# A change to a kernel

A Trainium2 kernel in Tile. Each change is traced through the code before it is run; then its result is given, and at the end why.

## The inputs

From the reference program:

~~~python
kernel_name = 'mk_adj_resnorm_d2_adj_512_1a5dda'
def setup_inputs(seed: int = 0):
    np.random.seed(seed)
    _w = jnp.asarray
    def _rec_inputs():
        import jax
        import jax.numpy as jnp
        _gk = jax.random.key(seed)
        x = 7.22e-05 + 1 * jax.random.normal(jax.random.fold_in(_gk, 1), (128, 128, 512), jnp.float32)
        _w = (1.0 + jnp.arange(128, dtype=jnp.float32)) ** -0.5
        _w = _w / _w.mean()
        _pij = jnp.clip(0.03125 * _w[:, None] * _w[None, :], 0.0, 1.0)
        _a = jax.random.uniform(jax.random.fold_in(_gk, 2), (128, 128, 128)) < _pij
        adj = _a.astype(jnp.int32)
        return x, adj
    x, adj = _rec_inputs()
    def _L0_gnn_setup():
        import jax, jax.numpy as jnp
        import numpy as np
        EMBED_DIM = 512
        N_HEADS = 8
        HEAD_DIM = EMBED_DIM // N_HEADS
        NEG_INF = -1000000000.0
        key = jax.random.key(seed)
        ks = jax.random.split(key, 10)
        bs, n_agents = (64, 256)
        inputs = jax.random.normal(ks[0], (bs, n_agents, EMBED_DIM), dtype=jnp.float32)
        adj = jax.random.randint(ks[1], (bs, n_agents, n_agents), 0, 2, dtype=jnp.int32)
        s = 1.0 / np.sqrt(EMBED_DIM)
        Wq = jax.random.normal(ks[2], (EMBED_DIM, EMBED_DIM), dtype=jnp.float32) * s
        Wk = jax.random.normal(ks[3], (EMBED_DIM, EMBED_DIM), dtype=jnp.float32) * s
        Wv = jax.random.normal(ks[4], (EMBED_DIM, EMBED_DIM), dtype=jnp.float32) * s
        Wo = jax.random.normal(ks[5], (EMBED_DIM, EMBED_DIM), dtype=jnp.float32) * s
        bq = jnp.zeros((EMBED_DIM,), jnp.float32)
        bk = jnp.zeros((EMBED_DIM,), jnp.float32)
        bv = jnp.zeros((EMBED_DIM,), jnp.float32)
        bo = jnp.zeros((EMBED_DIM,), jnp.float32)
        return {'inputs': inputs, 'adj': adj, 'Wq': Wq, 'bq': bq, 'Wk': Wk, 'bk': bk, 'Wv': Wv, 'bv': bv, 'Wo': Wo, 'bo': bo}
    _L0_gnn_all = _L0_gnn_setup()
    _L0_gnn_in = {k: v for k, v in _L0_gnn_all.items() if k in ('Wq', 'bq', 'Wk', 'bk', 'Wv', 'bv', 'Wo', 'bo', )}
    del _L0_gnn_all
    def _L1_gnn_setup():
        import jax, jax.numpy as jnp
        import numpy as np
        ALPHA = 0.2
        MASK_VAL = -1000000000.0
        key = jax.random.key(seed)
        k1, k2, k3, k4 = jax.random.split(key, 4)
        B, N, F_in, F_out = (8, 2048, 512, 512)
        h = jax.random.normal(k1, (B, N, F_in), dtype=jnp.float32)
        adj = jax.random.randint(k2, (B, N, N), 0, 2, dtype=jnp.int32)
        def xavier(k, shape, gain=1.414):
            fan_in, fan_out = (shape[0], shape[1])
            bound = gain * np.sqrt(6.0 / (fan_in + fan_out))
            return jax.random.uniform(k, shape, jnp.float32, -bound, bound)
        W = xavier(k3, (F_in, F_out))
        a = xavier(k4, (2 * F_out, 1))
        return {'h': h, 'adj': adj, 'W': W, 'a': a}
    _L1_gnn_all = _L1_gnn_setup()
    _L1_gnn_in = {k: v for k, v in _L1_gnn_all.items() if k in ('W', 'a', )}
    del _L1_gnn_all
    return {
        "x": x,
        "adj": adj,
        "L0_gnn_Wq": _L0_gnn_in["Wq"],
        "L0_gnn_bq": _L0_gnn_in["bq"],
        "L0_gnn_Wk": _L0_gnn_in["Wk"],
        "L0_gnn_bk": _L0_gnn_in["bk"],
        "L0_gnn_Wv": _L0_gnn_in["Wv"],
        "L0_gnn_bv": _L0_gnn_in["bv"],
        "L0_gnn_Wo": _L0_gnn_in["Wo"],
        "L0_gnn_bo": _L0_gnn_in["bo"],
        "L1_gnn_W": _L1_gnn_in["W"],
        "L1_gnn_a": _L1_gnn_in["a"],
    }
~~~

## The kernel

This version passes the check below.

~~~python
from contextlib import ExitStack
import concourse.bass as bass
import concourse.tile as tile
from concourse import mybir
from concourse.masks import make_identity
from concourse._compat import with_exitstack
F32 = mybir.dt.float32
I32 = mybir.dt.int32
AF = mybir.ActivationFunctionType
ALU = mybir.AluOpType
AX = mybir.AxisListType
N_BATCH = 128
@with_exitstack
def tile_two_graph_layers(ctx: ExitStack, tc: tile.TileContext, x, adj, wq, bq, wk, bk, wv, bv, wo, bo, w, a, out,
                          n_batch=N_BATCH):
    nc = tc.nc
    P = 128
    D = x.shape[2]
    NC = D // P
    H = 8
    DH = D // H
    G = 4
    NG = n_batch // G
    NEG = -1.0e9
    EPS = 1e-5
    ALPHA = 0.2
    const = ctx.enter_context(tc.tile_pool(name="const", bufs=1))
    two = ctx.enter_context(tc.tile_pool(name="two", bufs=2))
    small = ctx.enter_context(tc.tile_pool(name="small", bufs=4))
    ps_big = ctx.enter_context(tc.tile_pool(name="ps_big", bufs=2, space=bass.MemoryType.PSUM))
    ps = ctx.enter_context(tc.tile_pool(name="ps", bufs=4, space=bass.MemoryType.PSUM))
    X, ADJ, MASK, XT, QT, KT, V, PR, PRT, OT, X1, EI, EJ, AT, RI, ATT, ZT = ({} for _ in range(17))
    def load(g):
        X[g] = two.tile([P, G, D], F32, tag="x", name=f"x_{g}", bufs=4)
        ADJ[g] = two.tile([P, G, P], I32, tag="adj", name=f"adj_{g}", bufs=4)
        b0 = g * G
        if g == 0:
            for i in range(G):
                nc.sync.dma_start(X[g][:, i, :], x[i])
        else:
            nc.sync.dma_start(X[g], x[b0:b0 + G].rearrange("b n d -> n b d"))
        nc.sync.dma_start(ADJ[g], adj[b0:b0 + G].rearrange("b n m -> n b m"))
    load(0)
    ident = const.tile([P, P], F32, tag="ident", name="ident")
    make_identity(nc, ident)
    half = const.tile([P, 1], F32, tag="half", name="half")
    nc.gpsimd.memset(half, -0.5)
    def load_weight(src, name, queue):
        t = const.tile([P, NC, D], F32, tag=name, name=name)
        for c in range(NC):
            queue.dma_start(t[:, c, :], src[c * P:(c + 1) * P, :])
        return t
    def per_partition(src, name):
        t = const.tile([P, NC], F32, tag=name, name=name)
        nc.gpsimd.dma_start(t, src.rearrange("(c p) -> p c", p=P))
        return t
    def on_all_partitions(src, offset, name):
        t = const.tile([P, D], F32, tag=name, name=name)
        nc.gpsimd.dma_start(t, bass.AP(tensor=src.tensor, offset=src.offset + offset, ap=[[0, P], [1, D]]))
        return t
    wq_sb = load_weight(wq, "wq", nc.scalar)
    wk_sb = load_weight(wk, "wk", nc.sync)
    wv_sb = load_weight(wv, "wv", nc.scalar)
    wo_sb = load_weight(wo, "wo", nc.sync)
    w_sb = load_weight(w, "w", nc.sync)
    bq_sb = per_partition(bq, "bq")
    bk_sb = per_partition(bk, "bk")
    bv_bc = on_all_partitions(bv, 0, "bv")
    bo_bc = on_all_partitions(bo, 0, "bo")
    qscale = 1.0 / DH ** 0.5
    bqs = const.tile([P, NC], F32, tag="bqs", name="bqs")
    nc.vector.tensor_scalar_mul(bqs, bq_sb, qscale)
    def layer_norm(dst, src, name):
        st = small.tile([P, nc.vector.BN_STATS_DIM], F32, tag="st", name=f"st_{name}")
        mv = small.tile([P, nc.vector.BN_AGGR_DIM], F32, tag="mv", name=f"mv_{name}")
        rstd = small.tile([P, 1], F32, tag="rstd", name=f"rstd_{name}")
        nc.vector.bn_stats(st, src)
        nc.vector.bn_aggr(mv, st)
        nc.gpsimd.tensor_scalar(rstd, mv[:, 1:2], EPS, None, op0=ALU.add)
        nc.gpsimd.tensor_tensor(rstd, rstd, half, op=ALU.pow)
        nc.vector.tensor_scalar(dst, src, mv[:, 0:1], rstd, op0=ALU.subtract, op1=ALU.mult)
    wa_bc = []
    def fold_a_into_w():
        for s in range(2):
            a_bc = two.tile([P, D], F32, tag="o", name=f"a_bc{s}")
            nc.gpsimd.dma_start(a_bc, bass.AP(tensor=a.tensor, offset=a.offset + s * D, ap=[[0, P], [1, D]]))
            wa = const.tile([P, NC], F32, tag=f"wa{s}", name=f"wa{s}")
            for c in range(NC):
                scr = two.tile([P, D], F32, tag="y", name=f"wa_scr{s}_{c}")
                nc.vector.scalar_tensor_tensor(scr, w_sb[:, c, :], 1.0, a_bc, op0=ALU.mult, op1=ALU.mult,
                                               accum_out=wa[:, c:c + 1])
            rep = two.tile([P, NC, P], F32, tag="scr", name=f"wa_rep{s}")
            nc.vector.tensor_copy(rep, wa.unsqueeze(2).to_broadcast([P, NC, P]))
            p = ps.tile([P, NC, P], F32, tag="ps", name=f"pwa{s}")
            for c in range(NC):
                nc.tensor.transpose(p[:, c, :], rep[:, c, :], ident)
            t = const.tile([P, D], F32, tag=f"wa_bc{s}", name=f"wa_bc{s}")
            nc.vector.tensor_copy(t, p.rearrange("p c k -> p (c k)"))
            wa_bc.append(t)
    def x_transpose(b):
        g, i = divmod(b, G)
        if i == 0:
            MASK[g] = two.tile([P, G, P], I32, tag="mask", name=f"mask_{g}", bufs=3)
            nc.vector.tensor_scalar(MASK[g], ADJ[g], 0.0, None, op0=ALU.is_gt)
            XT[g] = two.tile([P, NC, G, P], F32, tag="xT", name=f"xT_{g}")
        p = ps.tile([P, NC, P], F32, tag="ps", name=f"pxT_{b}")
        for c in range(NC):
            nc.tensor.transpose(p[:, c, :], X[g][:, i, c * P:(c + 1) * P], ident)
        nc.vector.tensor_copy(XT[g][:, :, i, :], p)
    def heads_on_partitions(g, f, store, w_t, bias, scale, name):
        if f == 0:
            store[g] = two.tile([P, NC, G, P], F32, tag=name, name=f"{name}_{g}")
        p = ps.tile([P, G, P], F32, tag="ps", name=f"p{name}_{g}_{f}")
        for c in range(NC):
            nc.tensor.matmul(p, w_t[:, c, f * P:(f + 1) * P], XT[g][:, c, :, :],
                             start=(c == 0), stop=(c == NC - 1))
        nc.scalar.activation(store[g][:, f, :, :], p, AF.Identity, bias=bias[:, f:f + 1], scale=scale)
    def values(b):
        g, i = divmod(b, G)
        p = ps.tile([P, D], F32, tag="ps", name=f"pv_{b}")
        for c in range(NC):
            nc.tensor.matmul(p, XT[g][:, c, i, :], wv_sb[:, c, :], start=(c == 0), stop=(c == NC - 1))
        V[b] = two.tile([P, D], F32, tag="v", name=f"v_{b}", bufs=6)
        nc.vector.tensor_add(V[b], p, bv_bc)
    def attention_weights(b):
        g, i = divmod(b, G)
        s = ps_big.tile([P, 2, H // 2, P], F32, tag="big", name=f"s_{b}")
        for hp in range(H // 2):
            for j in range(2):
                r = slice(j * DH, (j + 1) * DH)
                nc.tensor.matmul(s[:, j, hp, :], QT[g][r, hp, i, :], KT[g][r, hp, i, :], start=True, stop=True)
        pr = two.tile([P, H, P], F32, tag="pr", name=f"pr_{b}")
        nc.gpsimd.memset(pr, NEG)
        nc.vector.copy_predicated(pr, MASK[g][:, i, :].unsqueeze(1).to_broadcast([P, H, P]),
                                  s.rearrange("p j h k -> p (j h) k"))
        nmax = small.tile([P, H], F32, tag="nmax", name=f"nmax_{b}")
        nc.vector.tensor_reduce(nmax, pr, AX.X, ALU.max, negate=True)
        tot = small.tile([P, H], F32, tag="tot", name=f"tot_{b}")
        for h in range(H):
            nc.scalar.activation(pr[:, h, :], pr[:, h, :], AF.Exp, bias=nmax[:, h:h + 1], scale=1.0,
                                 accum_out=tot[:, h:h + 1])
        nc.vector.reciprocal(tot, tot)
        nc.gpsimd.tensor_tensor(pr, pr, tot.unsqueeze(2).to_broadcast([P, H, P]), op=ALU.mult)
        PR[b] = pr
    def attention_weights_t(b):
        pr = PR.pop(b)
        pT = ps_big.tile([P, 2, H // 2, P], F32, tag="big", name=f"ppT_{b}")
        for j in range(2):
            for hp in range(H // 2):
                nc.tensor.transpose(pT[:, j, hp, :], pr[:, j * (H // 2) + hp, :], ident)
        PRT[b] = two.tile([P, 2, H // 2, P], F32, tag="prT", name=f"prT_{b}")
        nc.scalar.copy(PRT[b], pT)
    def attention_values(b):
        prT, v = PRT.pop(b), V.pop(b)
        po = ps.tile([P, H // 2, P], F32, tag="ps", name=f"po_{b}")
        for hp in range(H // 2):
            for j in range(2):
                h = 2 * hp + j
                nc.tensor.matmul(po[j * DH:(j + 1) * DH, hp, :], v[:, h * DH:(h + 1) * DH], prT[:, j, hp, :],
                                 start=True, stop=True)
        OT[b] = two.tile([P, H // 2, P], F32, tag="oT", name=f"oT_{b}")
        nc.scalar.copy(OT[b], po)
    def attention_output(b):
        g, i = divmod(b, G)
        oT = OT.pop(b)
        py = ps.tile([P, D], F32, tag="ps", name=f"py_{b}")
        for c in range(NC):
            nc.tensor.matmul(py, oT[:, c, :], wo_sb[:, c, :], start=(c == 0), stop=(c == NC - 1))
        o = two.tile([P, D], F32, tag="o", name=f"o_{b}")
        nc.vector.tensor_add(o, py, bo_bc)
        nc.vector.scalar_tensor_tensor(o, o, 0.0, X[g][:, i, :], op0=ALU.max, op1=ALU.add)
        X1[b] = two.tile([P, D], F32, tag="x1", name=f"x1_{b}", bufs=4)
        layer_norm(X1[b], o, f"0_{b}")
        for s, store in ((1, EJ), (0, EI)):
            store[b] = small.tile([P, 1], F32, tag=f"e{s}", name=f"e{s}_{b}")
            scr = two.tile([P, D], F32, tag="scr", name=f"scr{s}_{b}")
            nc.vector.scalar_tensor_tensor(scr, X1[b], 1.0, wa_bc[s], op0=ALU.mult, op1=ALU.mult,
                                           accum_out=store[b])
    def graph_weights(b):
        g, i = divmod(b, G)
        pj = ps.tile([P, P], F32, tag="ps", name=f"pj_{b}")
        nc.tensor.transpose(pj, EJ.pop(b).to_broadcast([P, P]), ident)
        e = two.tile([P, P], F32, tag="e", name=f"e_{b}")
        nc.vector.tensor_scalar(e, pj, EI.pop(b), None, op0=ALU.add)
        nc.vector.scalar_tensor_tensor(e, e, ALPHA, e, op0=ALU.mult, op1=ALU.max)
        at = two.tile([P, P], F32, tag="at", name=f"at_{b}")
        nc.gpsimd.memset(at, NEG)
        nc.vector.copy_predicated(at, ADJ[g][:, i, :], e)
        nmax = small.tile([P, 1], F32, tag="nmax1", name=f"nmax1_{b}")
        nc.vector.tensor_reduce(nmax, at, AX.X, ALU.max, negate=True)
        tot = small.tile([P, 1], F32, tag="tot1", name=f"tot1_{b}")
        nc.scalar.activation(at, at, AF.Exp, bias=nmax, scale=1.0, accum_out=tot)
        RI[b] = small.tile([P, 1], F32, tag="ri", name=f"ri_{b}")
        nc.vector.reciprocal(RI[b], tot)
        AT[b] = at
    def graph_weights_t(b):
        p = ps.tile([P, P], F32, tag="ps", name=f"pat_{b}")
        nc.tensor.transpose(p, AT.pop(b), ident)
        ATT[b] = two.tile([P, P], F32, tag="attT", name=f"attT_{b}")
        nc.vector.tensor_copy(ATT[b], p)
    def graph_mix(b):
        attT = ATT.pop(b)
        p = ps.tile([P, NC, P], F32, tag="ps", name=f"pz_{b}")
        for c in range(NC):
            nc.tensor.matmul(p[:, c, :], X1[b][:, c * P:(c + 1) * P], attT, start=True, stop=True)
        ZT[b] = two.tile([P, NC, P], F32, tag="zT", name=f"zT_{b}")
        nc.scalar.copy(ZT[b], p)
    def graph_output(b):
        zT = ZT.pop(b)
        p = ps.tile([P, D], F32, tag="ps", name=f"ph_{b}")
        for c in range(NC):
            nc.tensor.matmul(p, zT[:, c, :], w_sb[:, c, :], start=(c == 0), stop=(c == NC - 1))
        r = RI.pop(b)
        t = two.tile([P, D], F32, tag="t", name=f"t_{b}")
        nc.scalar.activation(t, p, AF.Exp, scale=r)
        nc.gpsimd.tensor_scalar(t, t, 1.0, -1.0, op0=ALU.min, op1=ALU.add)
        y = two.tile([P, D], F32, tag="y", name=f"y_{b}")
        nc.vector.scalar_tensor_tensor(y, p, r, t, op0=ALU.mult, op1=ALU.max)
        nc.gpsimd.tensor_tensor(y, y, X1.pop(b), op=ALU.add)
        layer_norm(y, y, f"1_{b}")
        nc.sync.dma_start(out[b], y)
    def slot(t):
        def at(stage, b):
            if 0 <= b < n_batch:
                stage(b)
        i = t % G
        g = t // G + 1
        projecting = 0 <= g < NG
        if i == 0 and 0 < g + 2 < NG:
            load(g + 2)
        at(graph_output, t - 3)
        at(attention_weights, t)
        at(attention_weights_t, t - 1)
        at(x_transpose, t + 2 * G)
        at(graph_weights, t - 2)
        if projecting:
            heads_on_partitions(g, i, QT, wq_sb, bqs, qscale, "qT")
        at(attention_values, t - 1)
        if projecting:
            heads_on_partitions(g, i, KT, wk_sb, bk_sb, 1.0, "kT")
        at(graph_weights_t, t - 2)
        at(attention_output, t - 1)
        at(graph_mix, t - 2)
        if projecting:
            values(t + G)
    with tc.manual_schedule(engines={mybir.EngineType.PE}):
        for t in range(-2 * G, n_batch + 3):
            if t == -1:
                fold_a_into_w()
            slot(t)
_INS = ["x", "adj", "L0_gnn_Wq", "L0_gnn_bq", "L0_gnn_Wk", "L0_gnn_bk", "L0_gnn_Wv", "L0_gnn_bv", "L0_gnn_Wo",
        "L0_gnn_bo", "L1_gnn_W", "L1_gnn_a"]
def kernel(**inputs):
    import numpy as _np
    import concourse.bacc as _bacc
    from concourse.bass_utils import run_bass_kernel_spmd as _run
    nc = _bacc.Bacc("TRN2", target_bir_lowering=False, num_devices=1)
    arrays, args = {}, []
    for name in _INS:
        v = _np.ascontiguousarray(inputs[name])
        arrays[f"in_{name}_dram"] = v
        args.append(nc.dram_tensor(f"in_{name}_dram", v.shape, mybir.dt.from_np(v.dtype), kind="ExternalInput").ap())
    shape = arrays["in_x_dram"].shape
    args.append(nc.dram_tensor("out_0_dram", shape, F32, kind="ExternalOutput").ap())
    with tile.TileContext(nc) as tc:
        tile_two_graph_layers(tc, *args)
    r = _run(nc, [arrays], core_ids=[0])
    return r.results[0]["out_0_dram"]
~~~

## The check

Each version is built for the chip and then run in the instruction-level simulator with its race detector on. The run must end, and the outputs must be finite and agree with the reference within bounds. A version can fail by a data race, a semaphore race, a deadlock, NaN or inf, wrong values, a read of memory that it has not written, or a refusal by the build. The simulator fills memory that was never written with NaN and refuses most reads of bytes that still belong to an earlier tile. Tile gives a tile its slot at its first write; tiles of one tag take their slots in the order in which the code first writes them, while other ready work may be reordered; a deadlock over slots is found when the kernel is built.

## Change 1, to the kernel above

~~~diff
--- before.py
+++ after.py
@@ -19,235 +19,415 @@
     NC = D // P
     H = 8
     DH = D // H
-    G = 4
-    NG = n_batch // G
+    HALF = D // 2
+    n_pair = n_batch // 2
     NEG = -1.0e9
     EPS = 1e-5
     ALPHA = 0.2
     const = ctx.enter_context(tc.tile_pool(name="const", bufs=1))
-    two = ctx.enter_context(tc.tile_pool(name="two", bufs=2))
+    work = ctx.enter_context(tc.tile_pool(name="work", bufs=2))
     small = ctx.enter_context(tc.tile_pool(name="small", bufs=4))
-    ps_big = ctx.enter_context(tc.tile_pool(name="ps_big", bufs=2, space=bass.MemoryType.PSUM))
-    ps = ctx.enter_context(tc.tile_pool(name="ps", bufs=4, space=bass.MemoryType.PSUM))
-    X, ADJ, MASK, XT, QT, KT, V, PR, PRT, OT, X1, EI, EJ, AT, RI, ATT, ZT = ({} for _ in range(17))
-    def load(g):
-        X[g] = two.tile([P, G, D], F32, tag="x", name=f"x_{g}", bufs=4)
-        ADJ[g] = two.tile([P, G, P], I32, tag="adj", name=f"adj_{g}", bufs=4)
-        b0 = g * G
-        if g == 0:
-            for i in range(G):
-                nc.sync.dma_start(X[g][:, i, :], x[i])
-        else:
-            nc.sync.dma_start(X[g], x[b0:b0 + G].rearrange("b n d -> n b d"))
-        nc.sync.dma_start(ADJ[g], adj[b0:b0 + G].rearrange("b n m -> n b m"))
+    ps_att = ctx.enter_context(tc.tile_pool(name="ps_att", bufs=1, space=bass.MemoryType.PSUM))
+    ps_acc = ctx.enter_context(tc.tile_pool(name="ps_acc", bufs=1, space=bass.MemoryType.PSUM))
+    ps = ctx.enter_context(tc.tile_pool(name="ps", bufs=3, space=bass.MemoryType.PSUM))
+    order = [("s", 0, .9), ("qk", 0, 1.75), ("qk", 1, 1.75), ("s", 1, .9), ("qk", 2, 1.75), ("qk", 3, 1.75),
+             ("pj", 0, .11), ("pj", 1, .11), ("qk", 4, 1.75), ("ppT", 0, .9), ("qk", 5, 1.75), ("pat", 0, .11),
+             ("pat", 1, .11), ("po", 0, 1.2), ("qk", 6, 1.75), ("zT", 0, .88), ("zT", 1, .88), ("ppT", 1, .9),
+             ("v", 0, .86), ("v", 1, .86), ("v", 2, .86), ("po", 1, 1.2), ("v", 3, .86), ("v", 4, .86),
+             ("v", 5, .86), ("v", 6, .86)] + [("w", j, .86) for j in range(7)] + [("xT", 0, .45), ("xT", 1, .45)] + \
+            [("o", j, .86) for j in range(7)]
+    lag = dict(xT=-2, qk=-1, v=-1, s=0, ppT=0, po=0, o=0, pj=1, pat=1, zT=1, w=1)
+    ends, clock = {}, 0.0
+    for name, j, took in order:
+        clock += took
+        ends[name, j] = clock
+    period = clock + 1.0
+    events = []
+    def at(name, j, p, delay, fn, *args):
+        events.append(((p + lag[name]) * period + ends[name, j] + delay, len(events), fn, args))
+    X, ADJ, MASK, XT, QK, V, PR, PRT, OT, X1, EI, EJ, AT, RI, ATT, ZT, Y = ({} for _ in range(17))
+    MV, RSTD, NMAX, TOT, BL, LX, LO, LZ, ST = ({} for _ in range(9))
+    def load(p):
+        X[p] = work.tile([P, 2, D], F32, tag="x", name=f"x_{p}", bufs=4)
+        ADJ[p] = work.tile([P, 2, P], I32, tag="adj", name=f"adj_{p}", bufs=5)
+        for i in range(2):
+            nc.sync.dma_start(X[p][:, i, :], x[2 * p + i])
+        nc.sync.dma_start(ADJ[p], adj[2 * p:2 * p + 2].rearrange("b n m -> n b m"))
     load(0)
     ident = const.tile([P, P], F32, tag="ident", name="ident")
     make_identity(nc, ident)
     half = const.tile([P, 1], F32, tag="half", name="half")
     nc.gpsimd.memset(half, -0.5)
-    def load_weight(src, name, queue):
-        t = const.tile([P, NC, D], F32, tag=name, name=name)
-        for c in range(NC):
-            queue.dma_start(t[:, c, :], src[c * P:(c + 1) * P, :])
-        return t
+    def block_weight(name, width):
+        return const.tile([P, 7, 2, width], F32, tag=name, name=name)
+    def load_block(t, k, queue, src, rows, cols):
+        for c in range(2):
+            queue.dma_start(t[:, k, c, :], src[rows * HALF + c * P:rows * HALF + (c + 1) * P, cols])
+    def weight_sums(t, eng):
+        b11, b21, b22, t1, t2, t3, t4 = (t[:, k, :, :] for k in range(7))
+        eng.tensor_tensor(t1, t3, b11, op=ALU.subtract)
+        eng.tensor_tensor(t2, b22, t1, op=ALU.subtract)
+        eng.tensor_tensor(t3, b22, t3, op=ALU.subtract)
+        eng.tensor_tensor(t4, b21, t2, op=ALU.subtract)
+    PRODUCTS = (("A", 0, 0), ("B", 5, 4), ("A", 1, 1), ("B", 6, 5), ("C", 4, 3), ("B", 3, 6), ("C", 7, 2))
+    LAST = (2, 5, 6)
+    def left_sums(tag, name, a, b, where):
+        s = work.tile([P, 4, 2, P], F32, tag=tag, name=f"{tag}_{name}", bufs=1)
+        a11, a12, a21, a22 = a[:, 0:2, :], a[:, 2:4, :], b[:, 0:2, :], b[:, 2:4, :]
+        where.tensor_tensor(s[:, 0], a21, a22, op=ALU.add)
+        where.tensor_tensor(s[:, 1], s[:, 0], a11, op=ALU.subtract)
+        where.tensor_tensor(s[:, 2], a11, a21, op=ALU.subtract)
+        where.tensor_tensor(s[:, 3], a12, s[:, 1], op=ALU.subtract)
+        return [a11, a12, a21, a22, s[:, 0], s[:, 1], s[:, 2], s[:, 3]]
     def per_partition(src, name):
         t = const.tile([P, NC], F32, tag=name, name=name)
         nc.gpsimd.dma_start(t, src.rearrange("(c p) -> p c", p=P))
         return t
-    def on_all_partitions(src, offset, name):
-        t = const.tile([P, D], F32, tag=name, name=name)
-        nc.gpsimd.dma_start(t, bass.AP(tensor=src.tensor, offset=src.offset + offset, ap=[[0, P], [1, D]]))
-        return t
-    wq_sb = load_weight(wq, "wq", nc.scalar)
-    wk_sb = load_weight(wk, "wk", nc.sync)
-    wv_sb = load_weight(wv, "wv", nc.scalar)
-    wo_sb = load_weight(wo, "wo", nc.sync)
-    w_sb = load_weight(w, "w", nc.sync)
+    everything = slice(0, D)
+    lo, hi = slice(0, HALF), slice(HALF, D)
+    wqk = block_weight("wqk", D)
+    load_block(wqk, 0, nc.scalar, wq, 0, everything)
+    load_block(wqk, 1, nc.scalar, wq, 1, everything)
+    load_block(wqk, 5, nc.sync, wk, 0, everything)
+    load_block(wqk, 2, nc.sync, wk, 1, everything)
+    load(1)
+    wv_b, wo_b, w_b = (block_weight(n, HALF) for n in ("wv", "wo", "w"))
+    for t, src, queue in ((wv_b, wv, nc.scalar), (wo_b, wo, nc.sync), (w_b, w, nc.sync)):
+        load_block(t, 0, queue, src, 0, lo)
+        load_block(t, 5, queue, src, 0, hi)
+        load_block(t, 1, queue, src, 1, lo)
+        load_block(t, 2, queue, src, 1, hi)
     bq_sb = per_partition(bq, "bq")
     bk_sb = per_partition(bk, "bk")
-    bv_bc = on_all_partitions(bv, 0, "bv")
-    bo_bc = on_all_partitions(bo, 0, "bo")
+    bv_sb = per_partition(bv, "bv")
+    bo_bc = const.tile([P, D], F32, tag="bo", name="bo")
+    nc.gpsimd.dma_start(bo_bc, bass.AP(tensor=bo.tensor, offset=bo.offset, ap=[[0, P], [1, D]]))
     qscale = 1.0 / DH ** 0.5
     bqs = const.tile([P, NC], F32, tag="bqs", name="bqs")
     nc.vector.tensor_scalar_mul(bqs, bq_sb, qscale)
-    def layer_norm(dst, src, name):
-        st = small.tile([P, nc.vector.BN_STATS_DIM], F32, tag="st", name=f"st_{name}")
-        mv = small.tile([P, nc.vector.BN_AGGR_DIM], F32, tag="mv", name=f"mv_{name}")
-        rstd = small.tile([P, 1], F32, tag="rstd", name=f"rstd_{name}")
-        nc.vector.bn_stats(st, src)
-        nc.vector.bn_aggr(mv, st)
-        nc.gpsimd.tensor_scalar(rstd, mv[:, 1:2], EPS, None, op0=ALU.add)
-        nc.gpsimd.tensor_tensor(rstd, rstd, half, op=ALU.pow)
-        nc.vector.tensor_scalar(dst, src, mv[:, 0:1], rstd, op0=ALU.subtract, op1=ALU.mult)
+    for k in range(2):
+        nc.vector.tensor_scalar_mul(wqk[:, k, :, :], wqk[:, k, :, :], qscale)
     wa_bc = []
     def fold_a_into_w():
         for s in range(2):
-            a_bc = two.tile([P, D], F32, tag="o", name=f"a_bc{s}")
+            a_bc = work.tile([P, D], F32, tag="t", name=f"a_bc{s}")
             nc.gpsimd.dma_start(a_bc, bass.AP(tensor=a.tensor, offset=a.offset + s * D, ap=[[0, P], [1, D]]))
-            wa = const.tile([P, NC], F32, tag=f"wa{s}", name=f"wa{s}")
+            wa = const.tile([P, 2, NC], F32, tag=f"wa{s}", name=f"wa{s}")
             for c in range(NC):
-                scr = two.tile([P, D], F32, tag="y", name=f"wa_scr{s}_{c}")
-                nc.vector.scalar_tensor_tensor(scr, w_sb[:, c, :], 1.0, a_bc, op0=ALU.mult, op1=ALU.mult,
-                                               accum_out=wa[:, c:c + 1])
-            rep = two.tile([P, NC, P], F32, tag="scr", name=f"wa_rep{s}")
-            nc.vector.tensor_copy(rep, wa.unsqueeze(2).to_broadcast([P, NC, P]))
+                for f in range(2):
+                    scr = work.tile([P, HALF], F32, tag="scr", name=f"wa_scr{s}_{c}_{f}", bufs=1)
+                    blk = ((0, 5), (1, 2))[c // 2][f]
+                    nc.vector.scalar_tensor_tensor(scr, w_b[:, blk, c % 2, :], 1.0, a_bc[:, f * HALF:(f + 1) * HALF],
+                                                   op0=ALU.mult, op1=ALU.mult, accum_out=wa[:, f, c:c + 1])
+            nc.vector.tensor_add(wa[:, 0, :], wa[:, 0, :], wa[:, 1, :])
+            rep = work.tile([P, NC, P], F32, tag="y", name=f"wa_rep{s}", bufs=3)
+            nc.vector.tensor_copy(rep, wa[:, 0, :].unsqueeze(2).to_broadcast([P, NC, P]))
             p = ps.tile([P, NC, P], F32, tag="ps", name=f"pwa{s}")
             for c in range(NC):
                 nc.tensor.transpose(p[:, c, :], rep[:, c, :], ident)
             t = const.tile([P, D], F32, tag=f"wa_bc{s}", name=f"wa_bc{s}")
             nc.vector.tensor_copy(t, p.rearrange("p c k -> p (c k)"))
             wa_bc.append(t)
-    def x_transpose(b):
-        g, i = divmod(b, G)
+    class Blocks:
+        def __init__(self, tag, name, width):
+            self.tag, self.name, self.width, self.bank = tag, name, width, {}
+        def psum(self, bank):
+            if bank not in self.bank:
+                self.bank[bank] = ps_acc.tile([P, self.width], F32, tag=f"acc{bank}", name=f"p{bank}{self.tag}_{self.name}")
+            return self.bank[bank]
+        def tile(self, what, bufs=1):
+            return work.tile([P, self.width], F32, tag=f"{what}{self.width}", name=f"{what}{self.tag}_{self.name}", bufs=bufs)
+    def rows_product(blk, weight, left, j):
+        bank, a_i, b_i = PRODUCTS[j]
+        first = bank not in blk.bank
+        out = blk.psum(bank)
+        for c in range(2):
+            nc.tensor.matmul(out, left[a_i][:, c, :], weight[:, b_i, c, :], start=first and c == 0,
+                             stop=j in LAST and c == 1, skip_group_check=True)
+    def columns_product(blk, weight, left, j):
+        bank, a_i, b_i = PRODUCTS[j]
+        first = bank not in blk.bank
+        out = blk.psum(bank)
+        for f in range(NC):
+            for c in range(2):
+                nc.tensor.matmul(out[:, f * P:(f + 1) * P], weight[:, b_i, c, f * P:(f + 1) * P], left[a_i][:, c, :],
+                                 start=first and f == 0 and c == 0,
+                                 stop=j in LAST and f == NC - 1 and c == 1, skip_group_check=True)
+    def layer_norm_stats(key, src):
+        st = small.tile([P, nc.vector.BN_STATS_DIM], F32, tag="st", name=f"st_{key}")
+        MV[key] = small.tile([P, nc.vector.BN_AGGR_DIM], F32, tag="mv", name=f"mv_{key}")
+        RSTD[key] = small.tile([P, 1], F32, tag="rstd", name=f"rstd_{key}")
+        nc.vector.bn_stats(st, src)
+        nc.vector.bn_aggr(MV[key], st)
+        nc.gpsimd.tensor_scalar(RSTD[key], MV[key][:, 1:2], EPS, None, op0=ALU.add)
+        nc.gpsimd.tensor_tensor(RSTD[key], RSTD[key], half, op=ALU.pow)
+    def layer_norm_apply(key, dst, src):
+        nc.vector.tensor_scalar(dst, src, MV.pop(key)[:, 0:1], RSTD.pop(key), op0=ALU.subtract, op1=ALU.mult)
+    def x_transpose(p, i):
         if i == 0:
-            MASK[g] = two.tile([P, G, P], I32, tag="mask", name=f"mask_{g}", bufs=3)
-            nc.vector.tensor_scalar(MASK[g], ADJ[g], 0.0, None, op0=ALU.is_gt)
-            XT[g] = two.tile([P, NC, G, P], F32, tag="xT", name=f"xT_{g}")
-        p = ps.tile([P, NC, P], F32, tag="ps", name=f"pxT_{b}")
+            XT[p] = [work.tile([P, NC, P], F32, tag=f"xT{j}", name=f"xT_{2 * p + j}", bufs=1) for j in range(2)]
+        ST[p, i] = ps.tile([P, NC, P], F32, tag="ps", name=f"pxT_{2 * p + i}")
         for c in range(NC):
-            nc.tensor.transpose(p[:, c, :], X[g][:, i, c * P:(c + 1) * P], ident)
-        nc.vector.tensor_copy(XT[g][:, :, i, :], p)
-    def heads_on_partitions(g, f, store, w_t, bias, scale, name):
-        if f == 0:
-            store[g] = two.tile([P, NC, G, P], F32, tag=name, name=f"{name}_{g}")
-        p = ps.tile([P, G, P], F32, tag="ps", name=f"p{name}_{g}_{f}")
-        for c in range(NC):
-            nc.tensor.matmul(p, w_t[:, c, f * P:(f + 1) * P], XT[g][:, c, :, :],
-                             start=(c == 0), stop=(c == NC - 1))
-        nc.scalar.activation(store[g][:, f, :, :], p, AF.Identity, bias=bias[:, f:f + 1], scale=scale)
-    def values(b):
-        g, i = divmod(b, G)
-        p = ps.tile([P, D], F32, tag="ps", name=f"pv_{b}")
-        for c in range(NC):
-            nc.tensor.matmul(p, XT[g][:, c, i, :], wv_sb[:, c, :], start=(c == 0), stop=(c == NC - 1))
-        V[b] = two.tile([P, D], F32, tag="v", name=f"v_{b}", bufs=6)
-        nc.vector.tensor_add(V[b], p, bv_bc)
-    def attention_weights(b):
-        g, i = divmod(b, G)
-        s = ps_big.tile([P, 2, H // 2, P], F32, tag="big", name=f"s_{b}")
+            nc.tensor.transpose(ST[p, i][:, c, :], X[p][:, i, c * P:(c + 1) * P], ident)
+    def x_transpose_out(p, i):
+        nc.scalar.copy(XT[p][i], ST.pop((p, i)))
+    def x_sums(p):
+        LX[p] = left_sums("sx", p, XT[p][0], XT[p][1], nc.gpsimd)
+    def qk_product(p, j):
+        if j == 0:
+            BL["qk", p] = Blocks("qk", p, D)
+        columns_product(BL["qk", p], wqk, LX[p], j)
+    def with_bias(dst, src, bias):
+        for f in range(NC):
+            nc.scalar.activation(dst[:, f * P:(f + 1) * P], src[:, f * P:(f + 1) * P], AF.Identity,
+                                 bias=bias[:, f:f + 1], scale=1.0)
+    def qk_p1(p):
+        b = BL["qk", p]
+        b.e1k, b.e1q = b.tile("e1a"), b.tile("e1b")
+        with_bias(b.e1k, b.bank["A"], bk_sb)
+        with_bias(b.e1q, b.bank["A"], bqs)
+    def qk_p6(p):
+        b = BL["qk", p]
+        b.u2 = b.tile("u2")
+        nc.vector.tensor_add(b.u2, b.bank["B"], b.e1k)
+    def qk_c11(p):
+        b = BL["qk", p]
+        for i in range(2):
+            for m in "qk":
+                QK[m, 2 * p + i] = work.tile([P, D], F32, tag=f"{m}T{i}", name=f"{m}T_{2 * p + i}", bufs=1)
+        with_bias(QK["q", 2 * p], b.bank["A"], bqs)
+    def qk_p7(p):
+        b = BL["qk", p]
+        b.u3 = b.tile("u3")
+        nc.vector.tensor_add(b.u3, b.bank["B"], b.e1k)
+    def qk_c22(p):
+        b = BL["qk", p]
+        nc.vector.tensor_add(QK["k", 2 * p + 1], b.bank["C"], b.u3)
+    def qk_c21(p):
+        b = BL["qk", p]
+        nc.vector.tensor_add(QK["q", 2 * p + 1], b.bank["B"], b.e1q)
+    def qk_c12(p):
+        b = BL.pop(("qk", p))
+        nc.vector.tensor_add(QK["k", 2 * p], b.bank["C"], b.u2)
+    def half_product(tag, p, j):
+        if j == 0:
+            BL[tag, p] = Blocks(tag, p, HALF)
+        weight, left = dict(v=(wv_b, LX), o=(wo_b, LO), w=(w_b, LZ))[tag]
+        rows_product(BL[tag, p], weight, left[p], j)
+    def half_p1(tag, p):
+        b = BL[tag, p]
+        b.e1l = b.tile("e1a")
+        b.e1r = b.e1l
+        if tag == "o":
+            b.e1r = b.tile("e1b")
+            nc.vector.tensor_add(b.e1r, b.bank["A"], bo_bc[:, hi])
+            nc.vector.tensor_add(b.e1l, b.bank["A"], bo_bc[:, lo])
+        else:
+            nc.scalar.copy(b.e1l, b.bank["A"])
+    def half_p6(tag, p):
+        b = BL[tag, p]
+        b.u2 = b.tile("u2")
+        nc.vector.tensor_add(b.u2, b.bank["B"], b.e1r)
+    def half_c11(tag, p):
+        b = BL[tag, p]
+        store, bufs = dict(v=(V, 2), o=(X1, 2), w=(Y, 1))[tag]
+        for i in range(2):
+            store[2 * p + i] = work.tile([P, D], F32, tag=f"c{tag}{i}", name=f"c{tag}_{2 * p + i}", bufs=bufs)
+        b.out = store
+        if tag == "o":
+            nc.vector.tensor_add(store[2 * p][:, lo], b.bank["A"], bo_bc[:, lo])
+        else:
+            nc.scalar.copy(store[2 * p][:, lo], b.bank["A"])
+    def half_p7(tag, p):
+        b = BL[tag, p]
+        b.u3 = b.tile("u3")
+        nc.vector.tensor_add(b.u3, b.bank["B"], b.e1r)
+    def half_c22(tag, p):
+        b = BL[tag, p]
+        nc.vector.tensor_add(b.out[2 * p + 1][:, hi], b.bank["C"], b.u3)
+    def half_c21(tag, p):
+        b = BL[tag, p]
+        nc.vector.tensor_add(b.out[2 * p + 1][:, lo], b.bank["B"], b.e1l)
+    def half_c12(tag, p):
+        b = BL.pop((tag, p))
+        nc.vector.tensor_add(b.out[2 * p][:, hi], b.bank["C"], b.u2)
+    def logits(p, i):
+        b = 2 * p + i
+        q, k = (QK[m, b].rearrange("r (h n) -> r h n", n=P) for m in "qk")
+        ST["s", b] = ps_att.tile([P, 2, H // 2, P], F32, tag="att", name=f"s_{b}")
         for hp in range(H // 2):
             for j in range(2):
                 r = slice(j * DH, (j + 1) * DH)
-                nc.tensor.matmul(s[:, j, hp, :], QT[g][r, hp, i, :], KT[g][r, hp, i, :], start=True, stop=True)
-        pr = two.tile([P, H, P], F32, tag="pr", name=f"pr_{b}")
-        nc.gpsimd.memset(pr, NEG)
-        nc.vector.copy_predicated(pr, MASK[g][:, i, :].unsqueeze(1).to_broadcast([P, H, P]),
-                                  s.rearrange("p j h k -> p (j h) k"))
-        nmax = small.tile([P, H], F32, tag="nmax", name=f"nmax_{b}")
-        nc.vector.tensor_reduce(nmax, pr, AX.X, ALU.max, negate=True)
-        tot = small.tile([P, H], F32, tag="tot", name=f"tot_{b}")
+                nc.tensor.matmul(ST["s", b][:, j, hp, :], q[r, hp, :], k[r, hp, :], start=True, stop=True)
+    def mask(p):
+        MASK[p] = work.tile([P, 2, P], I32, tag="mask", name=f"mask_{p}")
+        nc.vector.tensor_scalar(MASK[p], ADJ[p], 0.0, None, op0=ALU.is_gt)
+    def fill_logits(b):
+        PR[b] = work.tile([P, H, P], F32, tag="pr", name=f"pr_{b}")
+        nc.gpsimd.memset(PR[b], NEG)
+    def mask_logits(p, i):
+        b = 2 * p + i
+        nc.vector.copy_predicated(PR[b], MASK[p][:, i, :].unsqueeze(1).to_broadcast([P, H, P]),
+                                  ST.pop(("s", b)).rearrange("p j h k -> p (j h) k"))
+    def max_logits(b):
+        NMAX[b] = small.tile([P, H], F32, tag="nmax", name=f"nmax_{b}")
+        nc.vector.tensor_reduce(NMAX[b], PR[b], AX.X, ALU.max, negate=True)
+    def exp_logits(b):
+        TOT[b] = small.tile([P, H], F32, tag="tot", name=f"tot_{b}")
+        nmax = NMAX.pop(b)
         for h in range(H):
-            nc.scalar.activation(pr[:, h, :], pr[:, h, :], AF.Exp, bias=nmax[:, h:h + 1], scale=1.0,
-                                 accum_out=tot[:, h:h + 1])
+            nc.scalar.activation(PR[b][:, h, :], PR[b][:, h, :], AF.Exp, bias=nmax[:, h:h + 1], scale=1.0,
+                                 accum_out=TOT[b][:, h:h + 1])
+    def norm_logits(b):
+        tot = TOT.pop(b)
         nc.vector.reciprocal(tot, tot)
-        nc.gpsimd.tensor_tensor(pr, pr, tot.unsqueeze(2).to_broadcast([P, H, P]), op=ALU.mult)
-        PR[b] = pr
-    def attention_weights_t(b):
+        nc.gpsimd.tensor_tensor(PR[b], PR[b], tot.unsqueeze(2).to_broadcast([P, H, P]), op=ALU.mult)
+    def weights_t(b):
         pr = PR.pop(b)
-        pT = ps_big.tile([P, 2, H // 2, P], F32, tag="big", name=f"ppT_{b}")
+        ST["pT", b] = ps_att.tile([P, 2, H // 2, P], F32, tag="att", name=f"ppT_{b}")
         for j in range(2):
             for hp in range(H // 2):
-                nc.tensor.transpose(pT[:, j, hp, :], pr[:, j * (H // 2) + hp, :], ident)
-        PRT[b] = two.tile([P, 2, H // 2, P], F32, tag="prT", name=f"prT_{b}")
-        nc.scalar.copy(PRT[b], pT)
-    def attention_values(b):
+                nc.tensor.transpose(ST["pT", b][:, j, hp, :], pr[:, j * (H // 2) + hp, :], ident)
+    def weights_t_out(b):
+        PRT[b] = work.tile([P, 2, H // 2, P], F32, tag="prT", name=f"prT_{b}")
+        nc.scalar.copy(PRT[b], ST.pop(("pT", b)))
+    def mix_values(b):
         prT, v = PRT.pop(b), V.pop(b)
-        po = ps.tile([P, H // 2, P], F32, tag="ps", name=f"po_{b}")
+        ST["o", b] = ps.tile([P, H // 2, P], F32, tag="ps", name=f"po_{b}")
         for hp in range(H // 2):
             for j in range(2):
                 h = 2 * hp + j
-                nc.tensor.matmul(po[j * DH:(j + 1) * DH, hp, :], v[:, h * DH:(h + 1) * DH], prT[:, j, hp, :],
+                nc.tensor.matmul(ST["o", b][j * DH:(j + 1) * DH, hp, :], v[:, h * DH:(h + 1) * DH], prT[:, j, hp, :],
                                  start=True, stop=True)
-        OT[b] = two.tile([P, H // 2, P], F32, tag="oT", name=f"oT_{b}")
-        nc.scalar.copy(OT[b], po)
-    def attention_output(b):
-        g, i = divmod(b, G)
-        oT = OT.pop(b)
-        py = ps.tile([P, D], F32, tag="ps", name=f"py_{b}")
-        for c in range(NC):
-            nc.tensor.matmul(py, oT[:, c, :], wo_sb[:, c, :], start=(c == 0), stop=(c == NC - 1))
-        o = two.tile([P, D], F32, tag="o", name=f"o_{b}")
-        nc.vector.tensor_add(o, py, bo_bc)
-        nc.vector.scalar_tensor_tensor(o, o, 0.0, X[g][:, i, :], op0=ALU.max, op1=ALU.add)
-        X1[b] = two.tile([P, D], F32, tag="x1", name=f"x1_{b}", bufs=4)
-        layer_norm(X1[b], o, f"0_{b}")
+    def mix_values_out(p, i):
+        b = 2 * p + i
+        OT[b] = work.tile([P, NC, P], F32, tag=f"oT{i}", name=f"oT_{b}", bufs=1)
+        po = ST.pop(("o", b))
+        for f in range(NC):
+            nc.scalar.activation(OT[b][:, f, :], po[:, f, :], AF.Identity, bias=bv_sb[:, f:f + 1], scale=1.0)
+    def o_sums(p):
+        LO[p] = left_sums("so", p, OT.pop(2 * p), OT.pop(2 * p + 1), nc.gpsimd)
+    def residual0(p, i):
+        b = 2 * p + i
+        nc.vector.scalar_tensor_tensor(X1[b], X1[b], 0.0, X[p][:, i, :], op0=ALU.max, op1=ALU.add)
+        layer_norm_stats(f"0_{b}", X1[b])
+    def norm0(b):
+        layer_norm_apply(f"0_{b}", X1[b], X1[b])
+    def edge_terms(b):
         for s, store in ((1, EJ), (0, EI)):
             store[b] = small.tile([P, 1], F32, tag=f"e{s}", name=f"e{s}_{b}")
-            scr = two.tile([P, D], F32, tag="scr", name=f"scr{s}_{b}")
+            scr = work.tile([P, D], F32, tag="scr", name=f"scr{s}_{b}", bufs=1)
             nc.vector.scalar_tensor_tensor(scr, X1[b], 1.0, wa_bc[s], op0=ALU.mult, op1=ALU.mult,
                                            accum_out=store[b])
-    def graph_weights(b):
-        g, i = divmod(b, G)
-        pj = ps.tile([P, P], F32, tag="ps", name=f"pj_{b}")
-        nc.tensor.transpose(pj, EJ.pop(b).to_broadcast([P, P]), ident)
-        e = two.tile([P, P], F32, tag="e", name=f"e_{b}")
-        nc.vector.tensor_scalar(e, pj, EI.pop(b), None, op0=ALU.add)
+    def edge_row(b):
+        ST["j", b] = ps.tile([P, P], F32, tag="ps", name=f"pj_{b}")
+        nc.tensor.transpose(ST["j", b], EJ.pop(b).to_broadcast([P, P]), ident)
+    def fill_edges(b):
+        AT[b] = work.tile([P, P], F32, tag="at", name=f"at_{b}")
+        nc.gpsimd.memset(AT[b], NEG)
+    def edge_logits(p, i):
+        b = 2 * p + i
+        e = work.tile([P, P], F32, tag="e", name=f"e_{b}")
+        nc.vector.tensor_scalar(e, ST.pop(("j", b)), EI.pop(b), None, op0=ALU.add)
         nc.vector.scalar_tensor_tensor(e, e, ALPHA, e, op0=ALU.mult, op1=ALU.max)
-        at = two.tile([P, P], F32, tag="at", name=f"at_{b}")
-        nc.gpsimd.memset(at, NEG)
-        nc.vector.copy_predicated(at, ADJ[g][:, i, :], e)
-        nmax = small.tile([P, 1], F32, tag="nmax1", name=f"nmax1_{b}")
-        nc.vector.tensor_reduce(nmax, at, AX.X, ALU.max, negate=True)
-        tot = small.tile([P, 1], F32, tag="tot1", name=f"tot1_{b}")
-        nc.scalar.activation(at, at, AF.Exp, bias=nmax, scale=1.0, accum_out=tot)
+        nc.vector.copy_predicated(AT[b], ADJ[p][:, i, :], e)
+        NMAX["e", b] = small.tile([P, 1], F32, tag="nmax1", name=f"nmax1_{b}")
+        nc.vector.tensor_reduce(NMAX["e", b], AT[b], AX.X, ALU.max, negate=True)
+    def edge_exp(b):
+        TOT["e", b] = small.tile([P, 1], F32, tag="tot1", name=f"tot1_{b}")
+        nc.scalar.activation(AT[b], AT[b], AF.Exp, bias=NMAX.pop(("e", b)), scale=1.0, accum_out=TOT["e", b])
+    def edge_norm(b):
         RI[b] = small.tile([P, 1], F32, tag="ri", name=f"ri_{b}")
-        nc.vector.reciprocal(RI[b], tot)
-        AT[b] = at
-    def graph_weights_t(b):
-        p = ps.tile([P, P], F32, tag="ps", name=f"pat_{b}")
-        nc.tensor.transpose(p, AT.pop(b), ident)
-        ATT[b] = two.tile([P, P], F32, tag="attT", name=f"attT_{b}")
-        nc.vector.tensor_copy(ATT[b], p)
-    def graph_mix(b):
+        nc.vector.reciprocal(RI[b], TOT.pop(("e", b)))
+    def edges_t(b):
+        ST["at", b] = ps.tile([P, P], F32, tag="ps", name=f"pat_{b}")
+        nc.tensor.transpose(ST["at", b], AT.pop(b), ident)
+    def edges_t_out(b):
+        ATT[b] = work.tile([P, P], F32, tag="attT", name=f"attT_{b}")
+        nc.scalar.copy(ATT[b], ST.pop(("at", b)))
+    def mix_nodes(b):
         attT = ATT.pop(b)
-        p = ps.tile([P, NC, P], F32, tag="ps", name=f"pz_{b}")
+        ST["z", b] = ps.tile([P, NC, P], F32, tag="ps", name=f"pz_{b}")
         for c in range(NC):
-            nc.tensor.matmul(p[:, c, :], X1[b][:, c * P:(c + 1) * P], attT, start=True, stop=True)
-        ZT[b] = two.tile([P, NC, P], F32, tag="zT", name=f"zT_{b}")
-        nc.scalar.copy(ZT[b], p)
-    def graph_output(b):
-        zT = ZT.pop(b)
-        p = ps.tile([P, D], F32, tag="ps", name=f"ph_{b}")
-        for c in range(NC):
-            nc.tensor.matmul(p, zT[:, c, :], w_sb[:, c, :], start=(c == 0), stop=(c == NC - 1))
-        r = RI.pop(b)
-        t = two.tile([P, D], F32, tag="t", name=f"t_{b}")
-        nc.scalar.activation(t, p, AF.Exp, scale=r)
+            nc.tensor.matmul(ST["z", b][:, c, :], X1[b][:, c * P:(c + 1) * P], attT, start=True, stop=True)
+    def mix_nodes_out(p, i):
+        b = 2 * p + i
+        ZT[b] = work.tile([P, NC, P], F32, tag=f"zT{i}", name=f"zT_{b}", bufs=1)
+        nc.scalar.copy(ZT[b], ST.pop(("z", b)))
+    def z_sums(p):
+        LZ[p] = left_sums("sz", p, ZT.pop(2 * p), ZT.pop(2 * p + 1), nc.gpsimd)
+    def elu_exp(b):
+        t = work.tile([P, D], F32, tag="t", name=f"t_{b}")
+        ST["t", b] = t
+        nc.scalar.activation(t, Y[b], AF.Exp, scale=RI[b])
         nc.gpsimd.tensor_scalar(t, t, 1.0, -1.0, op0=ALU.min, op1=ALU.add)
-        y = two.tile([P, D], F32, tag="y", name=f"y_{b}")
-        nc.vector.scalar_tensor_tensor(y, p, r, t, op0=ALU.mult, op1=ALU.max)
-        nc.gpsimd.tensor_tensor(y, y, X1.pop(b), op=ALU.add)
-        layer_norm(y, y, f"1_{b}")
+    def elu_residual(b):
+        nc.vector.scalar_tensor_tensor(Y[b], Y[b], RI.pop(b), ST.pop(("t", b)), op0=ALU.mult, op1=ALU.max)
+        nc.gpsimd.tensor_tensor(Y[b], Y[b], X1.pop(b), op=ALU.add)
+    def stats1(b):
+        layer_norm_stats(f"1_{b}", Y[b])
+    def finish(b):
+        y = Y.pop(b)
+        layer_norm_apply(f"1_{b}", y, y)
         nc.sync.dma_start(out[b], y)
-    def slot(t):
-        def at(stage, b):
-            if 0 <= b < n_batch:
-                stage(b)
-        i = t % G
-        g = t // G + 1
-        projecting = 0 <= g < NG
-        if i == 0 and 0 < g + 2 < NG:
-            load(g + 2)
-        at(graph_output, t - 3)
-        at(attention_weights, t)
-        at(attention_weights_t, t - 1)
-        at(x_transpose, t + 2 * G)
-        at(graph_weights, t - 2)
-        if projecting:
-            heads_on_partitions(g, i, QT, wq_sb, bqs, qscale, "qT")
-        at(attention_values, t - 1)
-        if projecting:
-            heads_on_partitions(g, i, KT, wk_sb, bk_sb, 1.0, "kT")
-        at(graph_weights_t, t - 2)
-        at(attention_output, t - 1)
-        at(graph_mix, t - 2)
-        if projecting:
-            values(t + G)
-    with tc.manual_schedule(engines={mybir.EngineType.PE}):
-        for t in range(-2 * G, n_batch + 3):
-            if t == -1:
-                fold_a_into_w()
-            slot(t)
+    for p in range(n_pair):
+        if p > 1:
+            at("xT", 0, p, -1.6 * period, load, p)
+        at("xT", 0, p, 0, x_transpose, p, 0)
+        at("xT", 1, p, 0, x_transpose, p, 1)
+        at("xT", 0, p, .3, x_transpose_out, p, 0)
+        at("xT", 1, p, .3, x_transpose_out, p, 1)
+        at("xT", 1, p, 1.2, x_sums, p)
+        for j in range(7):
+            at("qk", j, p, 0, qk_product, p, j)
+        for j, fn in enumerate((qk_p1, qk_p6, qk_c11, qk_p7, qk_c22, qk_c21, qk_c12)):
+            at("qk", j, p, .1, fn, p)
+        at("s", 0, p, -3, mask, p)
+        for i in range(2):
+            b = 2 * p + i
+            at("s", i, p, 0, logits, p, i)
+            at("s", i, p, -4, fill_logits, b)
+            at("s", i, p, .1, mask_logits, p, i)
+            at("s", i, p, 1.4, max_logits, b)
+            at("s", i, p, 2.7, exp_logits, b)
+            at("s", i, p, 6.2, norm_logits, b)
+            at("ppT", i, p, 0, weights_t, b)
+            at("ppT", i, p, .1, weights_t_out, b)
+            at("po", i, p, 0, mix_values, b)
+            at("po", i, p, .1, mix_values_out, p, i)
+            at("pj", i, p, 0, edge_row, b)
+            at("pj", i, p, -2, fill_edges, b)
+            at("pj", i, p, .1, edge_logits, p, i)
+            at("pj", i, p, 1.5, edge_exp, b)
+            at("pj", i, p, 2.1, edge_norm, b)
+            at("pat", i, p, 0, edges_t, b)
+            at("pat", i, p, .1, edges_t_out, b)
+            at("zT", i, p, 0, mix_nodes, b)
+            at("zT", i, p, .1, mix_nodes_out, p, i)
+            late = 3.5 * (1 - i)
+            at("o", 6, p, .6 + late, residual0, p, i)
+            at("o", 6, p, 2.6 + late, norm0, b)
+            at("o", 6, p, 3.2 + late, edge_terms, b)
+            at("w", 6, p, .6 + late, elu_exp, b)
+            at("w", 6, p, 3.3 + late, elu_residual, b)
+            at("w", 6, p, 5.4 + late, stats1, b)
+            at("w", 6, p, 7.4 + late, finish, b)
+        at("po", 1, p, .8, o_sums, p)
+        at("zT", 1, p, .8, z_sums, p)
+        for tag in "vow":
+            for j, fn in enumerate((half_p1, half_p6, half_c11, half_p7, half_c22, half_c21, half_c12)):
+                at(tag, j, p, 0, half_product, tag, p, j)
+                at(tag, j, p, .1, fn, tag, p)
+    at("qk", 0, 0, -1, weight_sums, wqk, nc.vector)
+    at("qk", 6, 0, 0, weight_sums, wv_b, nc.vector)
+    at("v", 2, 0, 0, fold_a_into_w)
+    at("v", 3, 0, 0, weight_sums, wo_b, nc.gpsimd)
+    at("v", 4, 0, 0, weight_sums, w_b, nc.gpsimd)
+    engines = {mybir.EngineType.PE, mybir.EngineType.DVE, mybir.EngineType.Activation, mybir.EngineType.Pool,
+               mybir.EngineType.SP}
+    with tc.manual_schedule(engines=engines):
+        for _, _, fn, args in sorted(events, key=lambda e: e[:2]):
+            fn(*args)
 _INS = ["x", "adj", "L0_gnn_Wq", "L0_gnn_bq", "L0_gnn_Wk", "L0_gnn_bk", "L0_gnn_Wv", "L0_gnn_bv", "L0_gnn_Wo",
         "L0_gnn_bo", "L1_gnn_W", "L1_gnn_a"]
 def kernel(**inputs):
~~~

### Trace

1. The hunks, in order.
 - Constants: `G` goes; `HALF` (256) and `n_pair` (64) arrive.
 - Pools: `work` (SBUF, 2), `ps_att` (1), `ps_acc` (1), `ps` (3); an `order`/`lag` timetable and an `events` list.
 - `load` works on pairs: `x` has 4 slots, `adj` 5.
 - Weights become 7-block tiles `wqk`, `wv`, `wo`, `w`, with `weight_sums`, `left_sums` and `PRODUCTS`.
 - `bv` becomes per-partition; q blocks are scaled; `fold_a_into_w` reads blocks.
 - `Blocks`, `rows_product` and `columns_product` use PSUM tags accA, accB, accC.
 - Stages are split into smaller functions, placed by `at`, then sorted under a five-engine manual schedule.

2. PSUM space. `att` is 2*4*128*4 = 4096 B, two banks with one slot. accA, accB and accC take one bank each. `ps` takes three. That is 2+3+3 = 8, exactly the 8 banks.

3. SBUF space in bytes per partition.
 - Weights: 28672 + 3*14336 = 71680. Other constants: ident 512, bo 2048, wa_bc 4096, little ones under 500, about 7100.
 - x 16384, adj 5120, sx/so/sz 12288, t 4096, scr 2048, y 6144, xT 4096: 50176.
 - e1a/e1b/u2/u3: 8192 + 4096. qT/kT 8192; cv 8192, co 8192, cw 4096: 40960.
 - mask 2048, pr 8192, prT 8192, oT 4096, zT 4096, at/e/attT 3072: 29696. small: about 1300.
 - Sum is about 200900, against about 208 KiB. It fits with some 11 KiB over.

4. Is the seven-product algebra right? `weight_sums` unpacks slots 0..6 as b11, b21, b22, t1..t4, with b12 loaded in slot 5 (t3). t1 = b12-b11, t2 = b22-t1, t3 = b22-b12 (after t1 has read b12), t4 = b21-t2. Left sums: S1 = a21+a22, S2 = S1-a11, S3 = a11-a21, S4 = a12-S2. Products: A = a11*b11 (P1), then +a12*b21. B = S2*t2, then +S3*t3, then +a22*t4. C = S1*t1, then +S4*b22. u2 = B+P1 after j=1 and u3 = B+P1 after j=3. c22 = P5+u3, c21 = B+P1 after j=5, c12 = C+u2. With t4 negated, adding it is the usual subtraction. All four blocks come out right.

5. Biases and block places. For qk, b11/b21 are wq and b12/b22 are wk, so c11 and c21 are q, c12 and c22 are k. `e1k` enters u2 and u3 (both k), `e1q` enters c21, and c11 takes `bqs`: once each. q weights are scaled before the sums. For o, `e1r` carries bo[hi] and `e1l` bo[lo], matching the halves. V loses bv; `mix_values_out` adds `bv_sb[:, f:f+1]`. Output partition j*64+d in chunk hp is feature hp*128+j*64+d, as bv_sb is laid out, and normalised weights sum to 1, including fully masked rows. Equivalent.

6. Accumulation flags. Could a later column group in `columns_product` add to stale data? `start=first and f == 0 and c == 0` clears the bank's bits. The Trainium skill's PSUM page says that clearing covers the whole 2 KiB bank on the written quadrants, and a later matmul without the flag overwrites where bits are clear. So f=1, c=0 overwrites and c=1 adds. Products j=2, 3, 5, 6 add to set bits. Reads between them are mid-group; that page permits a synchronised read of a partial sum. Engine writes to the banks do not occur. Closed.

7. Are mid-group reads placed between the right products? Each reader is at `.1` after its product, and the next product is at least .86 later. qk_p6 at qk1+.1 = 4.5 precedes qk3 at 8.8; qk_p7 at 8.9 precedes qk5 at 13.42; c22 at 10.87 precedes qk6 at 16.59. Tile derives RAW and WAR edges from that order.

8. All engines follow one sorted list, so a deadlock needs a slot's new first write listed before its old last reader. Ends: s0 .9, qk0 2.65, s1 5.3, qk2 7.05, qk6 16.59, v0 20.11, v6 26.47, w0 27.33, w6 32.49, xT0 32.94, o0 34.25, o6 39.41; period 40.41. Relative to pair p:
 - x: load -112.54, last read `residual0` i=0 at 43.51. load(p+4) is at 49.10. Closed by 5.6. adj: last 49.53, slot reused at 89.5.
 - xT: written -47.58, last read v5 at -14.80, rewritten -7.17. sx: v6 at -13.94, rewritten -5.82.
 - qT/kT, one slot: pair p+1 writes q at 7.15; logits i=1 of p read at 5.3. The last `logits` read precedes the next pair's first write by 1.85, still ordered.
 - e1a256: v's c21 at 25.71, w's copy at 27.43; u2256: 26.57 against 28.29.
 - co: 36.07 to 79.7, reused at 116.9. cw: 69.56 to 83.8, reused at 109.97. so/sz/oT/zT likewise end well before reuse.
 - ri: four slots, 51.42 to 79.7, two per period. mv/rstd hold at most about three at once of four.
 - pr: fills -3.1 and 1.3, last read 19.25, next fill 37.31.

9. PSUM tags. In `ps`, pj0 is written at 8.91 and read at 9.01; pj1 9.02 and 9.12; pat, po, zT, xT follow with reads at most .3 later, before three more allocations. `att`: .9/1.0, 5.3/5.4, 11.67/11.77, 19.25/19.35. acc tags run qk, v, w, o without overlap; o's last read 39.51 precedes the next qk0 at 43.06.

10. Writers before readers. V is complete at -13.84, read at 14.84. o_sums 23.83 follows 23.13. z_sums 59.56 follows 58.86, before w0 at 67.74. X1 is complete at 39.51, residual0 at 40.01. Y is complete at 73.0, elu_exp at 73.5. wqk sums at -38.76 precede qk0 at -37.76; wv sums come at qk6 before v0. fold at v2 reads `w_b` slot 5 before the sums at v4 overwrite it. Loads 0 and 1 are issued ahead; load(2) at -31.7 precedes its transpose at 32.9.

11. Operands. GpSimd touches only SBUF tiles (xT, oT, zT, Y, weights and others). Each VectorE add takes at most one PSUM input. Logits row tiles 0 and 64 write banks j=0 and j=1 separately. `skip_group_check` is a builder argument whose handling the lines do not show.

12. No fault was found. The riskiest new access is the accumulating reuse of accA/B/C with reads between products, closed by the `first` flag and the `.1` placing. The tightest slot reuse is qT, closed by 5.3 before 7.15. The forecast is a pass, with residual doubt over the group checks.

Verdict before the run: it passes the check (chance of passing: 86 in 100).

### Result

The version passed the check.

## Why change 1 passed

A near version read memory that it had not written, or went out of bounds:

~~~text
RuntimeError: Attempt to read data for sbuf tensor wqk_85 (id: 10) accessed memory that's uninitialized
~~~

From that version to this one:

~~~diff
--- before.py
+++ after.py
@@ -419,5 +419,9 @@
                 at(tag, j, p, 0, half_product, tag, p, j)
                 at(tag, j, p, .1, fn, tag, p)
-    at("qk", 6, 0, 0, fold_a_into_w)
+    at("qk", 0, 0, -1, weight_sums, wqk, nc.vector)
+    at("qk", 6, 0, 0, weight_sums, wv_b, nc.vector)
+    at("v", 2, 0, 0, fold_a_into_w)
+    at("v", 3, 0, 0, weight_sums, wo_b, nc.gpsimd)
+    at("v", 4, 0, 0, weight_sums, w_b, nc.gpsimd)
     engines = {mybir.EngineType.PE, mybir.EngineType.DVE, mybir.EngineType.Activation, mybir.EngineType.Pool,
                mybir.EngineType.SP}
~~~

The riskiest place is the seven-block weights. `load_block` fills `wqk` blocks 0, 1, 5 and 2 only. Blocks 3, 4 and 6 get bytes from `weight_sums` alone, and block 5 must change from b12 to b22-b12. `at("qk", 0, 0, -1, weight_sums, wqk, nc.vector)` sorts at -38.76, one unit before product 0 at -37.76, so every derived block is written first. `wv_b` is summed at -23.82, before v0 at -20.30. For `w_b`, `fold_a_into_w` reads block 5 as b12 at -18.58 and the sums overwrite it at -15.66, long before w0 at 67.74.

The near version had no `weight_sums` events in its printed lines, and its run stopped on `wqk_85`, "uninitialized". The message names no instruction. The likely first reader is product 1, `("B", 5, 4)`, on block 4, since product 0 reads loaded block 0. The rule, from the message and the check: a matmul's read of SBUF bytes that nothing has written is refused. The run stopped there, so the near version's values, and the unwritten blocks of the other three weights, were not run.

The trace in hindsight. The forecast was right. Step 10 decided it: it placed `wqk` sums before qk0, `wv` sums before v0, and the fold before the `w_b` sums; step 4 settled which blocks the sums must write.

Step 12 is false in "The tightest slot reuse is qT": the write at 7.15 is to qT0, last read by `logits` i=0 at .9, a margin of 6.25, and qT1, read at 5.3, is rewritten at 13.52, while e1a256 (25.71, then 27.43) and u2256 (26.57, then 28.29) each have 1.72, and `scr` with `bufs=1` is reused within one `edge_terms` call.

Step 12 also names the accumulator banks as the riskiest access; the near run shows unwritten weight blocks breaking first. The result settles the open doubt on `skip_group_check` from step 11.

To carry over. When a change gives a weight tile extra blocks computed on chip, list which blocks the loads fill and check that the event computing the rest is scheduled before the first product reading them. Where a sum overwrites a loaded block, check that readers of the old value come earlier.
